# Patch pooling split between VectorE and ScalarE: every second tile of a plane group summed by ScalarE activations, with a second completion semaphore and a new slot schedule

A Trainium2 kernel in raw Bass, reviewed for correctness before it was run.

## The reference

~~~python
import numpy as np
import jax
import jax.numpy as jnp
def _softmax(x, axis=-1):
    return jax.nn.softmax(x, axis=axis)
def _gelu(x):
    return jax.nn.gelu(x, approximate=True)
def _silu(x):
    return jax.nn.silu(x)
def _sigmoid(x):
    return jax.nn.sigmoid(x)
def _layernorm(x, axis=-1, eps=1e-05):
    m = jnp.mean(x, axis=axis, keepdims=True)
    v = jnp.var(x, axis=axis, keepdims=True)
    return (x - m) / jnp.sqrt(v + eps)
def _scatter_add(tgt, idx, src, axis=0):
    return tgt.at[idx].add(src)
def _segment_sum(src, seg, n):
    return jax.ops.segment_sum(src, seg, n)
kernel_name = 'mk_vit_tower_d1_tok_img768_r4_1faef9'
def setup_inputs(seed: int=0):
    np.random.seed(seed)
    _w = jnp.asarray
    def _rec_inputs():
        import jax
        import jax.numpy as jnp
        _rk = jax.random.key(seed)
        x = -0.000147625 + 0.999875 * jax.random.normal(jax.random.fold_in(_rk, 1), (64, 12, 224, 224), jnp.float32)
        return x
    x = _rec_inputs()
    def _L0_tok_setup():
        import jax, jax.numpy as jnp
        import numpy as np
        IMG = 224
        PATCH = 16
        EMBED = 192
        C = 12
        B = 64
        key = jax.random.key(seed)
        k1, k2 = jax.random.split(key)
        x = jax.random.normal(k1, (B, C, IMG, IMG), dtype=jnp.float32)
        channel_weights = jax.random.normal(k2, (C, EMBED), dtype=jnp.float32)
        return {'x': x, 'channel_weights': channel_weights}
    _L0_tok_all = _L0_tok_setup()
    _L0_tok_in = {k: v for k, v in _L0_tok_all.items() if k in ('channel_weights',)}
    del _L0_tok_all
    def _L0_attn_setup():
        import jax, jax.numpy as jnp
        import numpy as np
        key = jax.random.key(seed)
        ks = jax.random.split(key, 4)
        B, S, D = (8, 512, 192)
        lim = (6.0 / (D + D)) ** 0.5
        Z = jax.random.normal(ks[0], (B, S, D), dtype=jnp.float32)
        Wq = jax.random.uniform(ks[1], (D, D), dtype=jnp.float32, minval=-lim, maxval=lim)
        Wk = jax.random.uniform(ks[2], (D, D), dtype=jnp.float32, minval=-lim, maxval=lim)
        Wv = jax.random.uniform(ks[3], (D, D), dtype=jnp.float32, minval=-lim, maxval=lim)
        bq = jnp.zeros((D,), dtype=jnp.float32)
        bk = jnp.zeros((D,), dtype=jnp.float32)
        bv = jnp.zeros((D,), dtype=jnp.float32)
        return {'Z': Z, 'Wq': Wq, 'bq': bq, 'Wk': Wk, 'bk': bk, 'Wv': Wv, 'bv': bv}
    _L0_attn_all = _L0_attn_setup()
    _L0_attn_in = {k: v for k, v in _L0_attn_all.items() if k in ('Wq', 'bq', 'Wk', 'bk', 'Wv', 'bv')}
    del _L0_attn_all
    def _L0_ffn_setup():
        import jax, jax.numpy as jnp
        import numpy as np
        DIM = 192
        NUM_EXPERTS = 4
        NUM_HEADS = 12
        HEAD_DIM = DIM // NUM_HEADS
        MLP_HID = 4 * DIM
        FC1_OUT = MLP_HID + 3 * DIM
        FC2_IN = MLP_HID + DIM
        FC2_OUT = 2 * DIM
        CAP_FACTOR = 0.5
        LN_EPS = 1e-06
        key = jax.random.key(seed)
        ks = jax.random.split(key, 4)
        B, N = (8, 256)
        return {'x': jax.random.normal(ks[0], (B, N, DIM), jnp.float32), 'w_router': jax.random.normal(ks[1], (NUM_EXPERTS, DIM), jnp.float32) * 0.02, 'gamma1': jnp.ones((DIM,), jnp.float32), 'beta1': jnp.zeros((DIM,), jnp.float32), 'w1': jax.random.normal(ks[2], (FC1_OUT, DIM), jnp.float32) * 0.02, 'b1': jnp.zeros((FC1_OUT,), jnp.float32), 'w2': jax.random.normal(ks[3], (FC2_OUT, FC2_IN), jnp.float32) * 0.02, 'b2': jnp.zeros((FC2_OUT,), jnp.float32)}
    _L0_ffn_all = _L0_ffn_setup()
    _L0_ffn_in = {k: v for k, v in _L0_ffn_all.items() if k in ('w_router', 'gamma1', 'beta1', 'w1', 'b1', 'w2', 'b2')}
    del _L0_ffn_all
    return {'x': x, 'L0_tok_channel_weights': _L0_tok_in['channel_weights'], 'L0_attn_Wq': _L0_attn_in['Wq'], 'L0_attn_bq': _L0_attn_in['bq'], 'L0_attn_Wk': _L0_attn_in['Wk'], 'L0_attn_bk': _L0_attn_in['bk'], 'L0_attn_Wv': _L0_attn_in['Wv'], 'L0_attn_bv': _L0_attn_in['bv'], 'L0_ffn_w_router': _L0_ffn_in['w_router'], 'L0_ffn_gamma1': _L0_ffn_in['gamma1'], 'L0_ffn_beta1': _L0_ffn_in['beta1'], 'L0_ffn_w1': _L0_ffn_in['w1'], 'L0_ffn_b1': _L0_ffn_in['b1'], 'L0_ffn_w2': _L0_ffn_in['w2'], 'L0_ffn_b2': _L0_ffn_in['b2']}
def reference(x, L0_tok_channel_weights, L0_attn_Wq, L0_attn_bq, L0_attn_Wk, L0_attn_bk, L0_attn_Wv, L0_attn_bv, L0_ffn_w_router, L0_ffn_gamma1, L0_ffn_beta1, L0_ffn_w1, L0_ffn_b1, L0_ffn_w2, L0_ffn_b2):
    import jax
    import jax.numpy as jnp
    def _L0_tok_ref(x, channel_weights):
        import jax, jax.numpy as jnp
        import numpy as np
        IMG = 224
        PATCH = 16
        EMBED = 192
        C = 12
        B = 64
        Bb, Cc, H, W = x.shape
        K = PATCH
        n = H // K
        pooled = x.reshape(Bb, Cc, n, K, n, K).sum(axis=(3, 5))
        out = jnp.einsum('bcij,ce->bije', pooled, channel_weights)
        return out.reshape(Bb, n * n, EMBED)
    def _L0_attn_ref(Z, Wq, bq, Wk, bk, Wv, bv):
        import jax, jax.numpy as jnp
        import numpy as np
        D = Z.shape[-1]
        scale = 1.0 / D ** 0.5
        Q = jnp.einsum('bsd,ed->bse', Z, Wq) + bq
        K = jnp.einsum('bsd,ed->bse', Z, Wk) + bk
        V = jnp.einsum('bsd,ed->bse', Z, Wv) + bv
        scores = jnp.einsum('bqd,bkd->bqk', Q, K) * scale
        attn = jax.nn.softmax(scores, axis=-1)
        Z_hat = jnp.einsum('bqk,bkd->bqd', attn, V)
        return Z_hat
    def _L0_ffn_ref(x, w_router, gamma1, beta1, w1, b1, w2, b2):
        import jax, jax.numpy as jnp
        import numpy as np
        DIM = 192
        NUM_EXPERTS = 4
        NUM_HEADS = 12
        HEAD_DIM = DIM // NUM_HEADS
        MLP_HID = 4 * DIM
        FC1_OUT = MLP_HID + 3 * DIM
        FC2_IN = MLP_HID + DIM
        FC2_OUT = 2 * DIM
        CAP_FACTOR = 0.5
        LN_EPS = 1e-06
        B, N, C = x.shape
        E = NUM_EXPERTS
        cap = int(CAP_FACTOR * N)
        m = np.array([C // 2 ** (E - 1 - e) for e in range(E)])
        in_mask = (np.arange(C)[None, :] < m[:, None]).astype(np.float32)
        in_mask = jnp.asarray(in_mask)
        out_mask = jnp.concatenate([in_mask, in_mask], axis=-1)
        logits = jnp.einsum('bnc,ec->bne', x, w_router)
        probs = jax.nn.softmax(logits, axis=-1)
        gate, idx = jax.lax.top_k(jnp.swapaxes(probs, 1, 2), cap)
        dispatch = jax.nn.one_hot(idx, N, dtype=x.dtype)
        combine = dispatch * gate[..., None]
        mu = jnp.mean(x, -1, keepdims=True)
        var = jnp.var(x, -1, keepdims=True)
        y = (x - mu) * jax.lax.rsqrt(var + LN_EPS) * gamma1 + beta1
        xg = jnp.einsum('becn,bnd->becd', dispatch, y)
        xg = xg * in_mask[None, :, None, :]
        h = jnp.einsum('becd,fd->becf', xg, w1) + b1
        h = jnp.einsum('becn,becf->bnf', dispatch, h)
        x_mlp, x_qkv = (h[..., :MLP_HID], h[..., MLP_HID:])
        qkv = x_qkv.reshape(B, N, 3, NUM_HEADS, HEAD_DIM).transpose(2, 0, 3, 1, 4)
        q, k, v = (qkv[0], qkv[1], qkv[2])
        scale = HEAD_DIM ** (-0.5)
        attn = jax.nn.softmax(jnp.einsum('bhqd,bhkd->bhqk', q, k) * scale, axis=-1)
        x_attn = jnp.einsum('bhqk,bhkd->bhqd', attn, v)
        x_attn = x_attn.transpose(0, 2, 1, 3).reshape(B, N, C)
        x_mlp = jax.nn.gelu(x_mlp, approximate=False)
        y2 = jnp.concatenate([x_mlp, x_attn], axis=-1)
        yg = jnp.einsum('becn,bnf->becf', dispatch, y2)
        o = jnp.einsum('becf,of->beco', yg, w2) + b2
        o = o * out_mask[None, :, None, :]
        z = jnp.einsum('becn,beco->bno', combine, o)
        x_mlp2, x_attn2 = (z[..., :C], z[..., C:])
        return x + x_mlp2 + x_attn2
    h = _L0_tok_ref(x, L0_tok_channel_weights)
    h = h + _L0_attn_ref(_layernorm(h, axis=-1), L0_attn_Wq, L0_attn_bq, L0_attn_Wk, L0_attn_bk, L0_attn_Wv, L0_attn_bv)
    h = h + _L0_ffn_ref(_layernorm(h, axis=-1), L0_ffn_w_router, L0_ffn_gamma1, L0_ffn_beta1, L0_ffn_w1, L0_ffn_b1, L0_ffn_w2, L0_ffn_b2)
    return h
_drawn_inputs = setup_inputs
def setup_inputs(seed=0):
    import zlib
    import numpy as np
    out = dict(_drawn_inputs(seed))
    spreads = {'L0_attn_bq': (0.0, 0.8),
     'L0_attn_bk': (0.0, 2.0),
     'L0_attn_bv': (0.0, 2.0),
     'L0_ffn_gamma1': (1.0, 0.6),
     'L0_ffn_beta1': (0.0, 0.8),
     'L0_ffn_b1': (0.0, 0.8),
     'L0_ffn_b2': (0.0, 2.0)}
    factors = {'L0_attn_Wq': 8.0,
     'L0_attn_Wk': 8.0,
     'L0_attn_Wv': 8.0,
     'L0_ffn_w_router': 8.0,
     'L0_ffn_w1': 8.0,
     'L0_ffn_w2': 8.0}
    for name, (base, spread) in spreads.items():
        noise = np.random.default_rng([zlib.crc32(name.encode()), seed]).standard_normal(out[name].shape)
        drawn = base * np.exp(spread * noise) if base else spread * noise
        out[name] = jnp.asarray(drawn.astype(out[name].dtype))
    for name, factor in factors.items():
        out[name] = (out[name] * factor).astype(out[name].dtype)
    return out
~~~

## The kernel before

This version passed the check below.

Parts that the change does not touch are left out, as marked.

~~~python
from contextlib import ExitStack
import numpy as np
import concourse.bass as bass
from concourse import mybir
ALU = mybir.AluOpType
ACT = mybir.ActivationFunctionType
AX = mybir.AxisListType
F32 = mybir.dt.float32
F16 = mybir.dt.float16
C, SIDE, PATCH = 12, 224, 16
GRID = SIDE // PATCH
T = GRID * GRID
HT = T // 2
D = 192
DC = D // 2
E = 4
CAP = T // 2
H, DH = 12, 16
HID = 4 * D
F1 = HID + 3 * D
NF = HID // 128
Z = 2 * C + 1
ZS = Z + 1
U = E * ZS
GRP = 8
QUAD = 4
PAIR = 2
TILES = 3
PLANES = PAIR * C // TILES
PP = PLANES * GRID
XROW = PATCH * SIDE
NX = 3
NSTACK = 3
KS = 3 * DH
ODD = 64
MISC = 4
ONE = 1
W_LOADS = 15
W12_LOADS = 5
NP = 8
NRES = 5
REPLACED = -1.0
LATE_W1 = 6
M_PARTS = ((0, HID // 2), (HID // 2, HID), (HID, HID + 2 * D), (HID + 2 * D, F1))
CONST = {}
_at = 0
for _name, _w in (("ident", 128), ("plane", TILES * PAIR * C), ("mask8", 128), ("one13", 128),
                  ("mask4", 4 * 32 + 4 * 5), ("col8", GRP), ("col4", QUAD), ("rep25", 128), ("rep13", 128),
                  ("rep12", 24), ("mask2", 24), ("emask", 2 * E), ("last", U), ("rowsel", GRID), ("half", 16)):
    CONST[_name] = (_at, _w)
    _at += _w
NCONST = _at
def constants():
# ... lines 54 to 59 left out
    put("ident", p == q)
    plane = np.zeros((PP, TILES, PAIR * C))
    for t in range(TILES):
        for r in range(PP):
            plane[r, t, t * PLANES + r // GRID] = 1
    put("plane", plane)
    put("mask8", p // 16 == q // 16)
# ... lines 67 to 74 left out
    put("rep12", (k[None, :] % 12 == np.arange(12)[:, None]))
    put("mask2", k[None, :] // 12 == k[:, None] // 12)
    d = np.arange(DC)[:, None, None] + DC * np.arange(2)[None, :, None]
    put("emask", d < (D >> (E - 1 - np.arange(E)))[None, None, :])
    put("last", (np.arange(U) % ZS == Z)[None, :])
    put("rowsel", p[:PP] % GRID == np.arange(GRID)[None, :])
    put("half", np.full((128, 16), -0.5))
    return c
PIECES = GRID // 2
ROUNDS = -(-CAP // 8)
AHEAD = 3
SETUP_TILES = 3
FC2 = 6
FC2_SLOTS = (0, 3, 6, 7, 8, 9)
MIX_LAG = 5
def pooling(dg, m, at, more=True, turn=1.2, behind=3.5):
    ops = []
    for t in range(TILES):
        for p in range(PIECES):
            slot = at[PIECES * t + p]
            ops.append((slot, ("pool", dg, m, t, p)))
        ops.append((slot + 1, ("own_row", dg, m, t)))
        if more or TILES * m + t + NX < TILES * GRP // PAIR:
            ops.append((slot + 2, ("fetch", dg, m, t)))
    ops += [(slot + behind, ("planes", dg, m)), (slot + behind + turn, ("tok", dg, m))]
    return ops
def steadily(start, pace):
    return [start + pace * k for k in range(TILES * PIECES)]
def cost(table, ops):
    return sum(table.get(op[0], 0) for op in ops if op[0] != "fc2" or table is TENSOR or op[3] == FC2 - 1)
def evenly(plan, count, first, end, quiet=(0, 0)):
    room = [0 if quiet[0] <= k < quiet[1] else max(cost(TENSOR, plan[k]) - cost(VECTOR, plan[k]), 0.05)
            for k in range(first, end)]
    upto = np.concatenate([[0], np.cumsum(room)])
    want = (np.arange(count) + 0.5) / count * upto[-1]
    where = np.searchsorted(upto, want, side="right") - 1
    return [first + int(k) for k in where]
def rounds(plan, dg, at):
    credit, r = 0, 0
    while r < ROUNDS:
        credit = min(credit + max(cost(TENSOR, plan[at]) - cost(VECTOR, plan[at]), 0.65), 2)
        if credit > 0:
            plan[at].append(("choose", dg, r))
# ... lines 118 to 121 left out
def routing(dg, at, wide=0):
    ops = [(at, ("take", dg)), (at + 1, ("norm1_scale", dg))]
    at += wide / 2
    ops += [(at + 3.5, ("norm1", dg)), (at + 4.5, ("norm1_turn", dg)), (at + 5.5, ("norm1_key", dg)),
            (at + 6.5, ("own_image", dg, 0, 0))]
    at += 7.5
# ... lines 128 to 140 left out
    for q in range(GRP // QUAD):
        for k, name in enumerate(("first_mix", "stream", "stream_turn", "stream_norm")):
            ops.append((at + (QUAD + 1) * (q + 1) - 0.5 + (k + 0.3 if k else 0), (name, dg, q)))
    at += 14
    ops += [(at, ("gate_scale", dg)), (at + 2 + wide / 2, ("gate_logits", dg)), (at + 5 + wide, ("gates", dg)),
# ... lines 146 to 157 left out
def prologue():
    front = []
    pieces = TILES * PIECES
    for m in range(GRP // PAIR):
        for slot, op in pooling(0, m, steadily(pieces * m, 1), True, 1.2 if m == GRP // PAIR - 1 else 7, 2.2):
            if op[0] not in ("pool", "fetch") or (op[0] == "pool" and TILES * m + op[3] >= SETUP_TILES) \
                    or (op[0] == "fetch" and TILES * m + op[3] >= SETUP_TILES):
                front.append((slot, op))
    end = pieces * GRP // PAIR + 3
    first, at = routing(0, end)
    front += first + [(at + 0.5 * r, ("choose", 0, r)) for r in range(ROUNDS)]
    front += [(end + 34.5, ("fuse", 0, 0)), (at - 4.5, ("fuse", 0, 1)), (at + 0.2, ("fuse", 0, 2))]
    front += choosing(0, at + 0.5 * ROUNDS + 1)
    front += pooling(1, 0, steadily(end + 9, 0.95))
    late = pooling(1, 1, steadily(end + 29, 0.65))
    front += [(at + 0.5 * ROUNDS + 1.7 + 0.5 * (op[0] == "tok") if op[0] in ("planes", "tok") else slot, op)
              for slot, op in late]
    plan = [in_order(front + turning(0, at + 0.5 * ROUNDS + 3))] + opening(0, False)
    for slot, op in in_slots(pooling(1, AHEAD - 1, steadily(1, 0.24))):
        if op[0] not in ("planes", "tok"):
            plan[min(slot, len(plan) - 1)].append(op)
    return sum(plan, [])
def opening(dg, tail):
    plan = []
# ... lines 182 to 196 left out
                ops += [("norm_turn", dg - 1, last, half) for half in range(2)]
            if i == 2:
                ops.append(("norm_back", dg - 1, last))
            if 2 <= i < 2 + FC2 // 2:
                ops += [("fc2", dg - 1, last, k) for k in range(2 * (i - 2), 2 * (i - 2) + 2)]
        if i == 1:
            ops.append(("values", dg, 0))
        if 1 <= i < 7:
            ops += [("peak", dg, 0, h) for h in range(2 * (i - 1), 2 * (i - 1) + 2)]
        if i == 5:
            ops.append(("shift", dg, 0, 0))
    ops.append(("shift", dg, 0, 1))
    return plan
RESIDUAL = {(0, 5): 0, (0, 8): 1, (1, 5): 2, (1, 8): 3, (2, 5): 4, (2, 8): 5, (3, 11): 6, (4, 2): 7}
TAKE = 22
VECTOR = {"peak": 0.45, "choose": 1.05, "first_max": 0.52, "take": 0.9, "norm1_scale": 0.9, "norm1": 0.8, "shift1": 1,
          "stream": 0.9, "stream_norm": 1.2, "gate_scale": 0.2, "gate_logits": 1.8, "gates": 2, "gate_rows": 0.4,
          "weigh": 0.6, "chosen": 0.3, "spread": 2.2, "project": 1.3, "norm_turn": 0.65, "fc2": 0.75, "gate8": 1.2, "tok": 0.25}
TENSOR = {"peak": 0.19, "score": 0.19, "mix": 0.65, "fc2": 0.89, "hidden": 2, "project": 1.33, "values": 0.66,
          "residual": 0.66, "norm_turn": 0.4, "norm_back": 0.34, "shift": 0.2, "turn_u": 0.18, "planes": 1, "tok": 0.15,
          "first_max": 0.66, "first_exp": 0.66, "first_mix": 0.7, "stream": 0.25, "stream_turn": 0.2,
          "stream_norm": 0.5, "norm1_turn": 0.2, "norm1_key": 0.35, "shift1_turn": 0.2, "shift1_key": 0.35}
def body(pool_next, with_next):
    plan = []
    for i in range(GRP):
        fill = [[] for h in range(H)]
        if i:
            fill[2] = [("shift", 0, i, 1)] + fill[2]
            for half in range(2):
                fill[2 + half] = [("norm_turn", 0, i - 1, half)] + fill[2 + half]
            fill[5] = [("norm_back", 0, i - 1)] + fill[5]
# ... lines 228 to 235 left out
        if i + 2 < GRP:
            fill[3 if i else 0].append(("stack", 0, i + 2))
        if i + 3 < GRP:
            fill[10] = [("project", 0, i + 3)] + fill[10]
        for h in range(H):
# ... lines 241 to 246 left out
            if h in (MIX_LAG, QUAD + MIX_LAG):
                ops.append(("mix", 0, i, h // QUAD - 1))
            if i and h == MIX_LAG - 4:
                ops.append(("mix", 0, i - 1, H // QUAD - 1))
    if not with_next:
        plan.append([("mix", 0, GRP - 1, H // QUAD - 1)])
        plan.append([("norm_turn", 0, GRP - 1, half) for half in range(2)])
        plan.append([("norm_back", 0, GRP - 1)])
        plan.append([("fc2", 0, GRP - 1, k) for k in range(FC2)])
        return sum(plan, [])
    plan += opening(1, True)
    front, at = routing(1, TAKE, 2)
    for slot, op in in_slots(front):
        plan[slot].append(op)
    began = int(at)
    at = rounds(plan, 1, began)
    quiet = (began, at + 4)
    for slot, op in in_slots(choosing(1, at + 2) + turning(1, at + 4.5)):
        plan[slot].append(op)
    pieces = TILES * PIECES
    at = evenly(plan, pieces * (GRP // PAIR - AHEAD), 0, TAKE - 4)
    front = [(2, ("planes", 1, AHEAD - 1)), (4, ("tok", 1, AHEAD - 1))]
    for m in range(AHEAD, GRP // PAIR):
        front += pooling(1, m, at[pieces * (m - AHEAD):], pool_next)
    if pool_next:
        at = evenly(plan, pieces * AHEAD, TAKE + 1, len(plan) - 3, quiet)
        for m in range(AHEAD):
            front += pooling(2, m, at[pieces * m:], behind=5)
    for slot, op in in_slots(front):
        if op[0] in ("planes", "tok") and op[1:] == (2, AHEAD - 1):
            continue
        into = plan[min(slot, len(plan) - 1)]
        peaks_at = [k for k, other in enumerate(into) if other[0] == "peak"]
        into.insert(peaks_at[0] if slot >= H * GRP and peaks_at else len(into), op)
    return sum(plan, [])
def ring_of(op):
    name, key = op[0], op[1:]
    if name == "hidden":
        ks = [("hid", key + (b,)) for b in range(NF // 2)]
        return ks, ks
    if name == "project":
        ks = [("q", key), ("k", key)]
        return ks, ks
# ... lines 290 to 292 left out
    if name == "fc2":
        g, i, k = key
        ks = [("B", (g, i))]
        return (ks if k == 0 else []), (ks if k == FC2 - 1 else [])
    if name in ONE_BANK:
        return [(name, key)], [(name, key)]
    return [], []
ONE_BANK = {"planes", "tok", "norm1_turn", "norm1_key", "first_max", "shift1_turn", "shift1_key", "first_exp",
# ... lines 301 to 320 left out
LINKS = {"take": 2, "norm1_scale": 2, "norm1": 1, "shift1": 2, "stream": 1, "stream_norm": 2, "gate_logits": 5,
         "gates": 5, "gate_rows": 1, "choose": 2, "weigh": 1, "gate8": 5}
def link_count(op):
    if op[0] == "choose" and op[2] == ROUNDS - 1:
        return 4
    return LINKS.get(op[0], 0)
def bass_vit_tower(nc, x, cw, Wq, bq, Wk, bk, Wv, bv, w_router, gamma, beta, w1, b1, w2, b2, consts, out):
    B = x.shape[0]
    NG = B // GRP
    sections = {"pro": prologue(), "loop": body(True, True), "pen": body(False, True), "last": body(False, False)}
    sections["first"] = []
    rings = {s: plan_ring(ops) for s, ops in sections.items()}
    links = {s: sum(link_count(op) for op in ops) for s, ops in sections.items()}
    ctx = ExitStack()
    with ctx:
        def sb(name, shape, dt=F32):
            return ctx.enter_context(nc.sbuf_tensor(name, shape, dt))
        def sem(name):
            return ctx.enter_context(nc.semaphore(name))
        cst = sb("cst", [128, NCONST])
        def const(name, rows=128):
            at, w = CONST[name]
            return cst[0:rows, at:at + w]
        ident = const("ident")
        xt = sb("xt", [PP, NX, XROW])
        psums = sb("psums", [PP, 2, TILES, GRID])
        spread_p = sb("spread_p", [PP, TILES, GRID, GRID])
        planesT = sb("planesT", [PAIR * C, T])
        tok_raw = sb("tok_raw", [HT, GRP // PAIR, 96])
        wtok = sb("wtok", [HT, 2, GRP, C])
        tmp = sb("tmp", [HT, 2, GRP, 26])
        var = sb("var", [HT, 8, 2 * GRP])
        a_tok = sb("a_tok", [HT, 2, GRP, 32])
        x_tok = sb("x_tok", [HT, 2, GRP, 16])
        aT = sb("aT", [128, T])
        tT = sb("tT", [128, T])
        tm = sb("tm", [128, 2, T])
        nm1 = sb("nm1", [HT, 2, GRP])
        P1 = sb("P1", [HT, QUAD, 2, T])
        uT = sb("uT", [128, T])
        xT = uT
        urec = sb("urec", [HT, 2, QUAD])
# ... lines 363 to 374 left out
        UT = sb("UT", [U, GRP, T])
# ... lines 376 to 392 left out
        WR = sb("WR", [128, 148])
        G4 = sb("G4", [128, QUAD, D])
        WI = sb("WI", [2 * C, 48])
        M = sb("M", [U, F1])
        w2T = sb("w2T", [128, NF + 2, D])
        score_ps, peak_ps = (ctx.enter_context(nc.psum_tensor(f"{n_}_ps", [128, 2, 512], F32)) for n_ in ("score", "peak"))
        misc_ps = [ctx.enter_context(nc.psum_tensor(f"misc{b}", [128, 512], F32)) for b in range(MISC)]
        banks = [score_ps[:, 0, :], score_ps[:, 1, :], peak_ps[:, 0, :], peak_ps[:, 1, :]]
        qk_dram = nc.dram_tensor("qk_scratch", (2, 2, 2, 2, DH, H // 2 * T), F16, kind="Internal").ap()
# ... lines 402 to 416 left out
        G = scratch(Z, D)
# ... lines 418 to 429 left out
        RT = sb("RT", [DC, 2, E])
# ... lines 431 to 433 left out
        L = UT[0:DC, :, :].rearrange("p i t -> p (i t)")[:, 3 * 2 * D:3 * 2 * D + 2 * U].rearrange("p (c e z) -> p c e z", c=2, e=E)
# ... lines 435 to 438 left out
        S12 = on_tok[0:C, 1, 2 * ZS:2 * ZS + 24]
        w_in, w12_in = sem("w_in"), sem("w12_in")
        late_full, late_free = sem("late_full"), sem("late_free")
        cst_in = sem("cst_in")
        zeroed = sem("zeroed")
        zeroed_dve = sem("zeroed_dve")
        turn_full, turn_free = sem("turn_full"), sem("turn_free")
        su_dve, su_pe, su_act, g_zero = sem("su_dve"), sem("su_pe"), sem("su_act"), sem("g_zero")
        bias_in = sem("bias_in")
        misc_full = [sem(f"misc_full{s}") for s in range(MISC)]
        misc_free = [sem(f"misc_free{s}") for s in range(MISC)]
        peak_full, peak_free = sem("peak_full"), sem("peak_free")
        score_full, score_free = sem("score_full"), sem("score_free")
        mixed, mixed1 = sem("mixed"), sem("mixed1")
        x_in = [sem(f"x_in{s}") for s in range(NX)]
        pooled, masked = sem("pooled"), sem("masked")
        planes_out = sem("planes_out")
        tokens_out = sem("tokens_out")
        dve_pow, gp_pow = sem("dve_pow"), sem("gp_pow")
        a_ready, aT_ready, tT_ready = sem("a_ready"), sem("aT_ready"), sem("tT_ready")
        tm_ready = sem("tm_ready")
        max1 = sem("max1")
        x_ready = sem("x_ready")
        P1_ready = sem("P1_ready")
        uT_ready = sem("uT_ready")
        z_ready, zT_ready = sem("z_ready"), sem("zT_ready")
        gates_in, gates_exp = sem("gates_in"), sem("gates_exp")
        prob_ready, sel_rows, sel_ready = sem("prob_ready"), sem("sel_rows"), sem("sel_ready")
        u_ready = sem("u_ready")
        UT_ready = sem("UT_ready")
        hid_ready = sem("hid_ready")
# ... lines 470 to 484 left out
        class At:
            def __init__(self, section, g):
                self.section, self.g = section, g
                self.place, self.per = rings[section]
                before = {"first": [], "pro": [], "loop": ["pro"], "pen": ["pro"], "last": ["pro", "pen"]}[section]
                self.turns = {"first": 0, "pro": 0, "loop": g, "pen": NG - 2, "last": NG - 2}[section]
                self.base = [sum(rings[s][1][k] for s in before) for k in range(MISC)]
                self.loop_per = rings["loop"][1]
                self.link_base = sum(links[s] for s in before)
                self.links = 0
            def uses(self, key):
                slot, k = self.place[key]
                return slot, self.turns * self.loop_per[slot] + self.base[slot] + k
            def link_at(self, k):
                return self.turns * links["loop"] + self.link_base + self.links + k
        def run(eng, steps):
            def walk(section, g):
                at = At(section, g)
                for op in sections[section]:
                    if op[0] in steps:
                        steps[op[0]](at, g + op[1], *op[1:])
                    at.links += link_count(op)
            walk("pro", 0)
            for g in range(NG - 2):
                walk("loop", g)
            walk("pen", NG - 2)
            walk("last", NG - 1)
        def x_tile(G_, t):
            first_plane = (G_ * (GRP // PAIR) + t // TILES) * PAIR * C + (t % TILES) * PLANES
            return x.rearrange("b c (i k) w -> (b c i) (k w)", k=PATCH)[bass.ds(first_plane * GRID, PP), :]
        def settled(eng):
            eng.sem_inc(waited, 1)
        turns = []
        for m in range(3):
            turns.append(([(wa_in[:, m, o, DC * c:DC * c + DC], DC * (2 * c + o), DC, DC)
                           for c in range(2) for o in range(2)], wa_T[:, m, :, :].rearrange("p c e -> p (c e)")))
        turns.append(([(wr_in[:, DC * c:DC * c + DC], E * c, E, DC) for c in range(2)],
                      RT[:, :, :].rearrange("p c e -> p (c e)")))
        turns.append(([(cwc[:, DC * c:DC * c + DC], C * c, C, DC) for c in range(2)],
                      cwcT[:, :, C:2 * C]))
        turns.append(([(Gc[:, DC * c:DC * c + DC], Z * c, Z, DC) for c in range(2)],
                      GcT[:, :, :].rearrange("p c e -> p (c e)")))
        NT = len(turns)
        late_turns = []
        for c in range(2):
            for f0 in range(0, 11, 4):
# ... lines 531 to 542 left out
        def _(sp):
# ... lines 544 to 557 left out
            for m, b in enumerate((gamma, beta)):
                for c in range(2):
                    sp.dma_start(gb[:, m, c:c + 1], b[DC * c:DC * c + DC].rearrange("(p a) -> p a", a=1)) \
                        .then_inc(w_in, 16)
            for t in range(NX + 1, NX + SETUP_TILES):
                sp.wait_ge(pooled, t - NX + 1)
                sp.dma_start(xt[:, t % NX, :], x_tile(0, t)).then_inc(x_in[t % NX], 16)
            sp.wait_ge(pooled, TILES * GRP // PAIR - 1)
            sp.dma_start(w1_in[:, 0:10, :], w1[0:1280, :].rearrange("(f p) d -> p f d", p=128)).then_inc(w12_in, 16)
            sp.dma_start(w1_in[0:F1 - 1280, 10, :], w1[1280:F1, :]).then_inc(w12_in, 16)
# ... lines 568 to 609 left out
        def _(pe):
# ... lines 611 to 648 left out
            pe.matmul(banks[1][:, 0:128], const("rep13", 13), A_rep[:, :, :].rearrange("p a b -> p (a b)"),
                      start=True, stop=True).then_inc(su_pe, 1)
            pe.matmul(banks[2][:, 128:276], const("rep25", Z), S_rep[:, :], start=True, stop=True) \
                .then_inc(su_pe, 1)
# ... lines 653 to 658 left out
            def ring(at, *key):
                slot, k = at.uses(key)
                pe.wait_ge(misc_free[slot], k)
                return misc_ps[slot], misc_full[slot]
            def fuse(at, G_, dg, part):
                if part < 2:
                    if part == 0:
# ... lines 666 to 682 left out
                mm.then_inc(su_pe, 1)
            def planes(at, G_, dg, m):
                ps, full = ring(at, "planes", (dg, m))
                pe.wait_ge(masked, 4 * G_ + m + 1)
                for t in range(TILES):
                    mm = pe.matmul(ps[0:PAIR * C, 0:T],
# ... lines 689 to 699 left out
            def turn_x(at, key, ready, n_):
# ... lines 701 to 704 left out
                mm.then_inc(full, 1)
            def norm1_turn(at, G_, dg):
                turn_x(at, ("norm1_turn", (dg,)), a_ready, G_ + 1)
            def norm1_key(at, G_, dg):
                ps, full = ring(at, "norm1_key", (dg,))
                pe.wait_ge(aT_ready, 2 * G_ + 1)
                pe.matmul(ps[:, 0:T], Abd[:, 0, :], aT[:, :], start=True, stop=True).then_inc(full, 1)
            def first_max(at, G_, dg, i):
                ps, full = ring(at, "first_max", (dg, i))
# ... lines 714 to 720 left out
            def shift1_key(at, G_, dg):
                ps, full = ring(at, "shift1_key", (dg,))
                pe.wait_ge(aT_ready, 2 * G_ + 2)
                pe.matmul(ps[:, 0:T], Abd[:, 1, :], xT[:, :], start=True, stop=True).then_inc(full, 1)
            def first_exp(at, G_, dg, i):
                ps, full = ring(at, "first_exp", (dg, i))
# ... lines 727 to 896 left out
        def _(act):
            act.dma_start(xt[:, 0, :], x_tile(0, 0)).then_inc(x_in[0], 16)
            act.wait_ge(w_in, 16 * W_LOADS)
            for t in range(1, NX):
                act.dma_start(xt[:, t, :], x_tile(0, t)).then_inc(x_in[t], 16)
            act.wait_ge(pooled, 1)
            act.dma_start(xt[:, 0, :], x_tile(0, NX)).then_inc(x_in[0], 16)
            for n_, (parts, dst) in enumerate(turns):
                if n_ == NT - 1:
# ... lines 906 to 914 left out
                act.copy(dst, src).then_inc(turn_free, 1)
            def fuse(at, G_, dg, part):
                if part < 2:
                    for n_ in range(LATE_W1 * part, LATE_W1 if part == 0 else len(late_turns)):
                        parts, dst = late_turns[n_]
                        act.wait_ge(late_full, n_ + 1)
# ... lines 921 to 923 left out
                for n4, (f, end) in enumerate(M_PARTS):
                    dst, src = M[:, f:end], banks[n4][0:U, 0:end - f]
                    if f == HID:
                        dst = dst.rearrange("u (m c d h) -> u m c d h", m=2, c=2, d=DH)
                        src = src.rearrange("u (m h c d) -> u m c d h", m=2, c=2, d=DH)
                        act.copy(dst[:, 0], src[:, 0])
                        dst, src = dst[:, 1], src[:, 1]
                    last = act.copy(dst, src)
                last.then_inc(su_act, 1)
            def ring(at, *key):
                slot, k = at.uses(key)
                act.wait_ge(misc_full[slot], k + 1)
                return misc_ps[slot], misc_free[slot]
            def fetch(at, G_, dg, m, t):
                n_ = TILES * m + t
                act.wait_ge(pooled, 12 * G_ + n_ + 1)
                over, n_ = divmod(n_ + NX, TILES * GRP // PAIR)
                act.dma_start(xt[:, n_ % NX, :], x_tile(G_ + over, n_)).then_inc(x_in[n_ % NX], 16)
            def planes(at, G_, dg, m):
                ps, free = ring(at, "planes", (dg, m))
                evac(planesT[:, :], ps[0:PAIR * C, 0:T], free, planes_out, 4 * G_ + m + 1)
            def evac(dst, src, free, ready, n_):
                act.copy(dst, src).then_inc(ready, 1)
                act.wait_ge(ready, n_)
                act.sem_inc(free, 1)
            def norm1_turn(at, G_, dg):
                ps, free = ring(at, "norm1_turn", (dg,))
                evac(aT[:, :], ps[:, 0:T], free, aT_ready, 2 * G_ + 1)
            def norm1_key(at, G_, dg):
                ps, free = ring(at, "norm1_key", (dg,))
                evac(tT[:, :], ps[:, 0:T], free, tT_ready, 2 * G_ + 1)
            def shift1_turn(at, G_, dg):
                ps, free = ring(at, "shift1_turn", (dg,))
                evac(xT[:, :], ps[:, 0:T], free, aT_ready, 2 * G_ + 2)
# ... lines 958 to 979 left out
            def residual(at, G_, dg, i):
                ps, free = ring(at, "residual", (dg, i))
                act.wait_ge(fin_ready, GRP * G_ + max(i - NRES + 1, 0) + ONE)
                for h in range(2):
                    last = act.activation(resid[:, i % NRES, h, :], ps[0:HT, D * h:D * h + D], ACT.Identity,
# ... lines 985 to 1018 left out
                act.wait_ge(score_full, H * n_ + h + 2)
                act.activation(Pb[:, at_:at_ + 2, :, :].rearrange("p s a b -> p s (a b)"), score_ps[0:HT, :, 0:2 * T],
                               ACT.Exp, scale=float(DH) ** -0.5).then_inc(score_free, 1)
            def mix(at, G_, dg, i, c):
                n_ = 3 * (GRP * G_ + i) + c
                slot, k = at.uses(("O", (dg, i, c)))
                act.wait_ge(mixed, QUAD * (n_ + 1))
                act.sem_inc(misc_full[slot], 1)
                act.wait_ge(on_ready, 2 * (GRP * G_ + i) + ONE)
                evac(oT[:, c, :], misc_ps[slot][:, 0:T], misc_free[slot], oT_ready, n_ + 1)
            def norm_back(at, G_, dg, i):
                n_ = GRP * G_ + i
                ps, free = ring(at, "norm_back", (dg, i))
                act.wait_ge(gated, n_ + ONE)
                evac(onT[0:DC, :, :].rearrange("p a b -> p (a b)"), ps[0:DC, 0:2 * T], free, onT_ready, n_ + 1)
            run(act, {"fuse": fuse, "fetch": fetch, "planes": planes, "norm1_turn": norm1_turn,
                      "norm1_key": norm1_key, "shift1_turn": shift1_turn, "shift1_key": shift1_key,
                      "first_exp": first_exp, "first_mix": first_mix, "stream_turn": stream_turn,
                      "gate_logits": gate_exp, "turn_u": turn_u, "residual": residual, "values": values,
                      "hidden": hidden, "project": project, "shift": shift, "score": score, "mix": mix,
                      "norm_back": norm_back})
        @block.vector
        def _(dve):
            def ring(at, *key):
                slot, k_ = at.uses(key)
                dve.wait_ge(misc_full[slot], k_ + 1)
                return misc_ps[slot], misc_free[slot]
            state = [0]
            def chain(at, ins):
                state[0] += 1
                ins.then_inc(link, 1)
                dve.wait_ge(link, at.link_at(state[0]))
            def linked(op, count):
                assert state[0] == count, (op, state[0])
                state[0] = 0
            def pool(at, G_, dg, m, t, p):
                n_ = TILES * m + t
                if p == 0:
                    dve.wait_ge(x_in[n_ % NX], 16 * (TILES * (GRP // PAIR) // NX * G_ + n_ // NX + 1))
                    dve.wait_ge(masked, 4 * G_ + max(m - 1, 0))
                v = xt[:, n_ % NX, :].rearrange("p (k j w) -> p j k w", k=PATCH, w=PATCH)
                last = dve.tensor_reduce(psums[:, m % 2, t, 2 * p:2 * p + 2], v[:, 2 * p:2 * p + 2, :, :],
                                         AX.XY, ALU.add)
                if p == PIECES - 1:
                    last.then_inc(pooled, 1)
            def fuse(at, G_, dg, part):
                if part == 0:
                    dve.wait_ge(w12_in, 16 * W12_LOADS)
# ... lines 1067 to 1071 left out
            def take(at, G_, dg):
                slot, k_ = at.uses(("tok", (dg, GRP // PAIR - 1)))
                dve.wait_ge(misc_free[slot], k_ + 1)
                v = tok_raw[:, :, :].rearrange("p m (h w x) -> p m h w x", h=2, w=2)
                chain(at, dve.tensor_copy(wtok[:, :, :, :].rearrange("p h (m b) c -> p m h (b c)", b=PAIR),
                                          v[:, :, :, 0, :]))
                for h in range(2):
                    last = dve.tensor_copy(z_tok[:, h, :, 0:C].rearrange("p (m b) c -> p m b c", b=PAIR),
                                           v[:, :, h, 1, :].rearrange("p m (b c) -> p m b c", b=PAIR))
                chain(at, last)
                linked("take", 2)
# ... lines 1083 to 1097 left out
            def first_max(at, G_, dg, i):
                ps, free = ring(at, "first_max", (dg, i))
                dve.tensor_reduce(nm1[:, :, i], ps[0:HT, 0:2 * T].rearrange("p (h k) -> p h k", h=2),
                                  AX.X, ALU.max, negate=True).then_inc(free, 1)
            def shift1(at, G_, dg):
                slot, k_ = at.uses(("first_max", (dg, GRP - 1)))
# ... lines 1104 to 1224 left out
            def peak(at, G_, dg, i, h):
# ... lines 1226 to 1229 left out
                dve.tensor_reduce(peaks[:, h // 6, :, :, h % 6 // 2].rearrange("p q s -> p s q"),
                                  peak_ps[0:HT, :, 0:2 * T].rearrange("p s (q k) -> p s q k", q=2),
                                  AX.X, ALU.max, negate=True).then_inc(peak_free, 1)
                if h % 6 == 4:
                    dve.wait_ge(peak_free, n_ + ONE)
# ... lines 1235 to 1289 left out
            dve.tensor_scalar(Gc, G, mean[:, 1:2], None, ALU.subtract).then_inc(su_dve, 1)
            for p in range(PIECES):
                pool(first, 0, 0, 0, 1, p)
            dve.wait_ge(su_pe, 5)
            dve.tensor_copy(A_rep[:, :, 0:13], banks[2][0:13, 0:13].unsqueeze(1).broadcast_to([13, 8, 13]))
# ... lines 1295 to 1309 left out
            last.then_inc(su_dve, 1)
            for p in range(PIECES):
                pool(first, 0, 0, 0, 2, p)
            dve.wait_ge(su_pe, 9)
            done(dve.tensor_tensor(Abd[:, 0, :], banks[1][:, 0:128], const("mask8"), ALU.mult))
# ... lines 1315 to 1320 left out
            dve.tensor_copy(WI[:, 24:48], ident[0:24, 0:24]).then_inc(su_dve, 1)
            run(dve, {"fuse": fuse, "pool": pool, "tok": tok, "take": take, "norm1_scale": norm1_scale, "norm1": norm1,
                      "first_max": first_max, "shift1": shift1, "stream": stream, "stream_norm": stream_norm,
                      "gate_scale": gate_scale, "gate_logits": gate_logits, "gates": gates,
                      "gate_rows": gate_rows, "weigh": weigh, "choose": choose, "chosen": chosen, "spread": spread,
                      "gate8": gates8, "project": project, "peak": peak, "norm_turn": norm_turn, "fc2": fc2})
        @block.gpsimd
        def _(pool_e):
            gp = pool_e
            gp.memset(G, 0.0).then_inc(g_zero, 1)
            gp.memset(ks[ODD // 2:ODD, :, :, :], 1.0)
            gp.memset(ks[ODD + ODD // 2:2 * ODD, :, :, :], 1.0).then_inc(zeroed, 1)
            gp.wait_ge(zeroed, 1)
            gp.wait_ge(cst_in, 16)
            def own_row(at, G_, dg, m, t):
                if t == 0:
                    gp.wait_ge(planes_out, 4 * G_ + m)
                gp.wait_ge(pooled, 12 * G_ + TILES * m + t + 1)
                last = gp.tensor_tensor(
                    spread_p[:, t, :, :],
                    psums[:, m % 2, t, :].unsqueeze(1).broadcast_to([PP, GRID, GRID]),
                    const("rowsel", PP).unsqueeze(2).broadcast_to([PP, GRID, GRID]), ALU.mult)
                if t == TILES - 1:
                    last.then_inc(masked, 1)
            def rsqrt(G_, n_):
                gp.wait_ge(dve_pow, 3 * G_ + n_)
                gp.tensor_tensor(var[:, 2, :], var[:, 1, :], const("half", HT), ALU.pow).then_inc(gp_pow, 1)
            def norm1_scale(at, G_, dg):
                rsqrt(G_, 1)
            def gate_scale(at, G_, dg):
                rsqrt(G_, 2)
            def gate_logits(at, G_, dg):
                rsqrt(G_, 3)
            def own_image(at, G_, dg, i, second):
                if i == 0:
                    gp.wait_ge(tT_ready, 2 * G_ + second + 1)
                if i >= 2:
                    slot, k_ = at.uses((("first_max", "first_exp")[second], (dg, i - 2)))
                    gp.wait_ge(misc_full[slot], k_ + 1)
                settled(gp)
                gp.tensor_scalar(tm[:, i % 2, :], tT[:, :], const("col8")[:, i:i + 1], 1.0, ALU.mult, ALU.mult) \
                    .then_inc(tm_ready, 1)
            def fc2(at, G_, dg, i, k_):
                if k_ == FC2 - 1:
                    n_ = GRP * G_ + i
                    gp.wait_ge(gated, n_ + 1 + ONE)
                    gp.wait_ge(resid_ready, n_ + 1)
                    gp.tensor_tensor(fin[:, i % 2, :, :], fin[:, i % 2, :, :], resid[:, i % NRES, :, :], ALU.add) \
                        .then_inc(fin_ready, 1)
            run(gp, {"own_row": own_row, "norm1_scale": norm1_scale, "gate_scale": gate_scale,
                     "gate_logits": gate_logits, "own_image": own_image, "fc2": fc2})
_INS = ["x", "L0_tok_channel_weights", "L0_attn_Wq", "L0_attn_bq", "L0_attn_Wk", "L0_attn_bk", "L0_attn_Wv",
        "L0_attn_bv", "L0_ffn_w_router", "L0_ffn_gamma1", "L0_ffn_beta1", "L0_ffn_w1", "L0_ffn_b1",
        "L0_ffn_w2", "L0_ffn_b2"]
def kernel(**inputs):
    import concourse.bacc as _bacc
    from concourse.bass_utils import run_bass_kernel_spmd as _run
    nc = _bacc.Bacc("TRN2", target_bir_lowering=False, num_devices=1)
    arrays, args = {}, []
    for name in _INS:
        a = np.ascontiguousarray(inputs[name])
        arrays[f"in_{name}_dram"] = a
        args.append(nc.dram_tensor(f"in_{name}_dram", a.shape, mybir.dt.from_np(a.dtype), kind="ExternalInput").ap())
    arrays["in_consts_dram"] = constants()
    args.append(nc.dram_tensor("in_consts_dram", (128, NCONST), F32, kind="ExternalInput").ap())
    shape = (inputs["x"].shape[0], T, D)
    args.append(nc.dram_tensor("out_0_dram", shape, F32, kind="ExternalOutput").ap())
# ... lines 1388 to 1391 left out
~~~

## The change

The change relieves VectorE by moving the pooling of tile `t == SPLIT` of each pair of images in the steady-state body to ScalarE. There, 14 `Identity` activations per tile, each with `accum_out`, sum one 16x16 window into one column of `psums`. VectorE's remaining 14 pieces per pair are spread over the same slots, and the windows run beside the third tile's pieces. `pooled` is divided into `pooled` and `pooled_act`, and `wait_pooled` picks the semaphore and count for each tile.

~~~diff
--- before.py
+++ after.py
@@ -86,17 +86,24 @@
 SETUP_TILES = 3
 FC2 = 6
 FC2_SLOTS = (0, 3, 6, 7, 8, 9)
 MIX_LAG = 5
-def pooling(dg, m, at, more=True, turn=1.2, behind=3.5):
+def pooling(dg, m, at, more=True, turn=1.2, behind=3.5, split=False):
     ops = []
     for t in range(TILES):
-        for p in range(PIECES):
-            slot = at[PIECES * t + p]
-            ops.append((slot, ("pool", dg, m, t, p)))
+        if split and t == SPLIT:
+            first, until = at[PIECES] + 0.5, at[2 * PIECES - 1] + 1
+            for j in range(GRID):
+                slot = first + (until - first) * j / GRID
+                ops.append((slot, ("window", dg, m, t, j)))
+        else:
+            for p in range(PIECES):
+                slot = at[PIECES * (t - (split and t > SPLIT)) + p]
+                ops.append((slot, ("pool", dg, m, t, p)))
         ops.append((slot + 1, ("own_row", dg, m, t)))
         if more or TILES * m + t + NX < TILES * GRP // PAIR:
             ops.append((slot + 2, ("fetch", dg, m, t)))
+    slot = max(slot, until) if split else slot
     ops += [(slot + behind, ("planes", dg, m)), (slot + behind + turn, ("tok", dg, m))]
     return ops
 def steadily(start, pace):
     return [start + pace * k for k in range(TILES * PIECES)]
@@ -208,8 +215,9 @@
     ops.append(("shift", dg, 0, 1))
     return plan
 RESIDUAL = {(0, 5): 0, (0, 8): 1, (1, 5): 2, (1, 8): 3, (2, 5): 4, (2, 8): 5, (3, 11): 6, (4, 2): 7}
 TAKE = 22
+SPLIT = 1
 VECTOR = {"peak": 0.45, "choose": 1.05, "first_max": 0.52, "take": 0.9, "norm1_scale": 0.9, "norm1": 0.8, "shift1": 1,
           "stream": 0.9, "stream_norm": 1.2, "gate_scale": 0.2, "gate_logits": 1.8, "gates": 2, "gate_rows": 0.4,
           "weigh": 0.6, "chosen": 0.3, "spread": 2.2, "project": 1.3, "norm_turn": 0.65, "fc2": 0.75, "gate8": 1.2, "tok": 0.25}
 TENSOR = {"peak": 0.19, "score": 0.19, "mix": 0.65, "fc2": 0.89, "hidden": 2, "project": 1.33, "values": 0.66,
@@ -262,17 +270,17 @@
     at = rounds(plan, 1, began)
     quiet = (began, at + 4)
     for slot, op in in_slots(choosing(1, at + 2) + turning(1, at + 4.5)):
         plan[slot].append(op)
-    pieces = TILES * PIECES
+    pieces = (TILES - 1) * PIECES
     at = evenly(plan, pieces * (GRP // PAIR - AHEAD), 0, TAKE - 4)
     front = [(2, ("planes", 1, AHEAD - 1)), (4, ("tok", 1, AHEAD - 1))]
     for m in range(AHEAD, GRP // PAIR):
-        front += pooling(1, m, at[pieces * (m - AHEAD):], pool_next)
+        front += pooling(1, m, at[pieces * (m - AHEAD):], pool_next, split=True)
     if pool_next:
         at = evenly(plan, pieces * AHEAD, TAKE + 1, len(plan) - 3, quiet)
         for m in range(AHEAD):
-            front += pooling(2, m, at[pieces * m:], behind=5)
+            front += pooling(2, m, at[pieces * m:], behind=5, split=True)
     for slot, op in in_slots(front):
         if op[0] in ("planes", "tok") and op[1:] == (2, AHEAD - 1):
             continue
         into = plan[min(slot, len(plan) - 1)]
@@ -343,8 +351,9 @@
             return cst[0:rows, at:at + w]
         ident = const("ident")
         xt = sb("xt", [PP, NX, XROW])
         psums = sb("psums", [PP, 2, TILES, GRID])
+        spent = sb("spent", [PP, PATCH, PATCH])
         spread_p = sb("spread_p", [PP, TILES, GRID, GRID])
         planesT = sb("planesT", [PAIR * C, T])
         tok_raw = sb("tok_raw", [HT, GRP // PAIR, 96])
         wtok = sb("wtok", [HT, 2, GRP, C])
@@ -450,9 +459,9 @@
         peak_full, peak_free = sem("peak_full"), sem("peak_free")
         score_full, score_free = sem("score_full"), sem("score_free")
         mixed, mixed1 = sem("mixed"), sem("mixed1")
         x_in = [sem(f"x_in{s}") for s in range(NX)]
-        pooled, masked = sem("pooled"), sem("masked")
+        pooled, pooled_act, masked = sem("pooled"), sem("pooled_act"), sem("masked")
         planes_out = sem("planes_out")
         tokens_out = sem("tokens_out")
         dve_pow, gp_pow = sem("dve_pow"), sem("gp_pow")
         a_ready, aT_ready, tT_ready = sem("a_ready"), sem("aT_ready"), sem("tT_ready")
@@ -511,8 +520,18 @@
             walk("last", NG - 1)
         def x_tile(G_, t):
             first_plane = (G_ * (GRP // PAIR) + t // TILES) * PAIR * C + (t % TILES) * PLANES
             return x.rearrange("b c (i k) w -> (b c i) (k w)", k=PATCH)[bass.ds(first_plane * GRID, PP), :]
+        def windowed(G_, n_):
+            return n_ % TILES == SPLIT and (G_ > 1 or (G_ == 1 and n_ >= TILES * AHEAD))
+        def done_by(act_too, G_, n_):
+            per = TILES * GRP // PAIR
+            return sum(windowed(*divmod(k, per)) == act_too for k in range(per * G_ + n_ + 1))
+        def wait_pooled(eng, G_, n_):
+            if windowed(G_, n_):
+                eng.wait_ge(pooled_act, done_by(True, G_, n_))
+            else:
+                eng.wait_ge(pooled, done_by(False, G_, n_))
         def settled(eng):
             eng.sem_inc(waited, 1)
         turns = []
         for m in range(3):
@@ -935,11 +954,21 @@
                 act.wait_ge(misc_full[slot], k + 1)
                 return misc_ps[slot], misc_free[slot]
             def fetch(at, G_, dg, m, t):
                 n_ = TILES * m + t
-                act.wait_ge(pooled, 12 * G_ + n_ + 1)
+                wait_pooled(act, G_, n_)
                 over, n_ = divmod(n_ + NX, TILES * GRP // PAIR)
                 act.dma_start(xt[:, n_ % NX, :], x_tile(G_ + over, n_)).then_inc(x_in[n_ % NX], 16)
+            def window(at, G_, dg, m, t, j):
+                n_ = TILES * m + t
+                if j == 0:
+                    act.wait_ge(x_in[n_ % NX], 16 * (TILES * (GRP // PAIR) // NX * G_ + n_ // NX + 1))
+                    act.wait_ge(masked, 4 * G_ + max(m - 1, 0))
+                v = xt[:, n_ % NX, :].rearrange("p (k j w) -> p j k w", k=PATCH, w=PATCH)
+                last = act.activation(spent[:, :, :], v[:, j, :, :], ACT.Identity,
+                                      accum_out=psums[:, m % 2, t, j:j + 1])
+                if j == GRID - 1:
+                    last.then_inc(pooled_act, 1)
             def planes(at, G_, dg, m):
                 ps, free = ring(at, "planes", (dg, m))
                 evac(planesT[:, :], ps[0:PAIR * C, 0:T], free, planes_out, 4 * G_ + m + 1)
             def evac(dst, src, free, ready, n_):
@@ -1030,9 +1059,9 @@
                 n_ = GRP * G_ + i
                 ps, free = ring(at, "norm_back", (dg, i))
                 act.wait_ge(gated, n_ + ONE)
                 evac(onT[0:DC, :, :].rearrange("p a b -> p (a b)"), ps[0:DC, 0:2 * T], free, onT_ready, n_ + 1)
-            run(act, {"fuse": fuse, "fetch": fetch, "planes": planes, "norm1_turn": norm1_turn,
+            run(act, {"fuse": fuse, "window": window, "fetch": fetch, "planes": planes, "norm1_turn": norm1_turn,
                       "norm1_key": norm1_key, "shift1_turn": shift1_turn, "shift1_key": shift1_key,
                       "first_exp": first_exp, "first_mix": first_mix, "stream_turn": stream_turn,
                       "gate_logits": gate_exp, "turn_u": turn_u, "residual": residual, "values": values,
                       "hidden": hidden, "project": project, "shift": shift, "score": score, "mix": mix,
@@ -1334,9 +1363,9 @@
             gp.wait_ge(cst_in, 16)
             def own_row(at, G_, dg, m, t):
                 if t == 0:
                     gp.wait_ge(planes_out, 4 * G_ + m)
-                gp.wait_ge(pooled, 12 * G_ + TILES * m + t + 1)
+                wait_pooled(gp, G_, TILES * m + t)
                 last = gp.tensor_tensor(
                     spread_p[:, t, :, :],
                     psums[:, m % 2, t, :].unsqueeze(1).broadcast_to([PP, GRID, GRID]),
                     const("rowsel", PP).unsqueeze(2).broadcast_to([PP, GRID, GRID]), ALU.mult)
~~~

## The check

The check is the build for the chip, then a run in the instruction-level simulator with its race detector on. The run must end, and the outputs must be finite and agree with the reference within bounds. The ways it can end:

A. it passes
B. a data race: two accesses to the same memory (SBUF, PSUM or DRAM) that nothing orders, a PSUM bank conflict among them
C. a semaphore race: a wait that different increments can meet, or an increment or clear that is not ordered with a wait and can change what the wait sees
D. deadlock or hang: instructions wait on each other for ever, whether the build finds the cycle, the simulator stops, or the run times out
E. NaN or inf turns up in an output or on the way
F. wrong values: finite, but they differ from the reference by more than the check allows
G. a read of memory that was never written or still holds another tile's data, or an access out of bounds
H. the build refuses the kernel: no space, an operand or instruction that the hardware rules do not allow, or a check of the builder such as low-precision accumulation
I. the chip stops the program with an error

## The review, before the run

**Counts.** `pooled` has VectorE as its only incrementer and `pooled_act` only ScalarE. `windowed` is true for G=1 from tile 9 and for every later group. That matches the `split=True` calls: (g+1, m=3) and (g+2, m=0..2). `done_by` counts tiles in global order, and each engine finishes its own tiles in that order. For example, `fetch` of (1, tile 7) waits for `pooled` 20, which is right. The setup waits on `pooled` lie in G=0 and are unchanged. Safe.

**xt and psums.** Slot `n_ % NX` equals `t`, and `x_in` counts are as before. `fetch` of a windowed tile waits for ScalarE's own last window before the DMA overwrites it. A window waits `masked >= 4*G_ + max(m-1, 0)`, the same guard VectorE uses. Safe as long as `masked` means that all three rows are done.

**Shapes and numerics.** `v[:, j]` is [112,16,16], matching `spent`, and `accum_out` is [112,1] fp32. `Identity` is already used in `residual`, and the Trainium skill's ScalarE page lists the accumulator as an ordinary output. `spent` is only ever written, and by one in-order engine. Write-after-write there is a small doubt.

**own_row order (least trusted).** `masked` is raised only by `if t == TILES - 1`, so it assumes that gpsimd runs t=0, 1, 2 in order. PE's `planes` reads all three `spread_p[:, t]` behind that single wait.
- With S = at[13] - at[7], the last window sits at at[13] + 1 - (S+0.5)/14.
- `own_row` t=1 sits one slot later, at at[13] + 2 - (S+0.5)/14.
- `own_row` t=2 sits at at[13] + 1.
- For S below 13.5, t=2 therefore has the smaller time. With S near 8 the two are about at[13]+1.0 and at[13]+1.4.

If `in_slots` (not shown) sorts by the fractional time before truncating, gpsimd runs t=2 first and raises `masked` before it writes `spread_p[:, 1]`. PE's `planes` then reads that row with nothing ordering it against the gpsimd write. If `in_slots` only truncates and keeps list order, both land in bucket at[13]+1 with t=1 first, and this is safe. No later gpsimd increment seems to reach PE in the three slots before `planes`.

**take against tok.** `evenly(plan, 14, 0, TAKE - 4)` places pieces in slots 0..17.
- Slot 17 (image 1, h=5) holds a `mix`, a `norm_back` and probably a `residual`. Its room is about 1.6 of roughly 7, far above the 0.5/14 needed for the last piece to land there. So at[13] = 17 and `until` = 18.
- `slot = max(slot, until)` gives 18, `planes` lands at 21.5 and `tok` at 22.7, which truncates to 22.
- Before the change `tok` was at 17 + 4.7 = 21.7, which truncates to 21.
- `take` is at TAKE = 22. The routing operations are appended to `plan[22]` before `front` is, and below slot 96 `front` inserts at `len(into)`.

VectorE therefore meets `take` before `tok(1, 3)`. `take` waits `misc_free[slot] >= k_ + 1` for exactly that tok use. Only VectorE's own `tok` step, later in its queue, can free that bank. VectorE stops for good in the first body trip, even if the own_row order is benign.

**Which shows first.** If the rows are swapped, `planes(1, 3)` at slot 21 runs on PE before the stall at slot 22 exhausts all progress. A happens-before detector then reports the data race first. If the rows are not swapped, the stall is the first failure. Fractional offsets used throughout the schedule make a sort by time inside `in_slots` somewhat more likely than plain truncation.

**Other deadlock paths.** Fetch of (m-1, t) precedes the pooling of (m, t) by about eight pieces, several slots. The window waits on `masked` refer to rows well earlier in the plan. Fine.

Chances: A 3%, B 51%, C 1%, D 41%, E 0.5%, F 1.5%, G 0.5%, H 1%, I 0.5%.

Forecast: B

## The result

The version failed with a data race.

~~~text
RaceCondition: Single-core race (core 0)
WRITE(spent) without proper synchronization with prior op WRITE(spent) which is Activation instruction #127, but this WRITE is only synchronized with Activation instructions through #125.
Prior Instruction I-13658 : ACT Activation wait:S[masked]>=6 out=[dt.float32@spent_set:[[256, 112], [1, 256]], dt.float32@psums_set+56:[[84, 112], [1, 1]]] in=[dt.float32@xt_set+3584:[[10752, 112], [224, 16], [1, 16]], 0, 1, 0] func=ActivationFunctionType.Identity 
Current Instruction I-13659 : ACT Activation out=[dt.float32@spent_set:[[256, 112], [1, 256]], dt.float32@psums_set+57:[[84, 112], [1, 1]]] in=[dt.float32@xt_set+3600:[[10752, 112], [224, 16], [1, 16]], 0, 1, 0] func=ActivationFunctionType.Identity 
~~~

## The repair

A later version passed the same check. Against the failing version:

~~~diff
--- before.py
+++ after.py
@@ -81,31 +81,32 @@
     put("half", np.full((128, 16), -0.5))
     return c
 PIECES = GRID // 2
 ROUNDS = -(-CAP // 8)
 AHEAD = 3
 SETUP_TILES = 3
 FC2 = 6
 FC2_SLOTS = (0, 3, 6, 7, 8, 9)
 MIX_LAG = 5
-def pooling(dg, m, at, more=True, turn=1.2, behind=3.5, split=False):
-    ops = []
+def pooling(dg, m, at, more=True, turn=1.2, behind=3, split=False):
+    ops, row = [], 0
     for t in range(TILES):
         if split and t == SPLIT:
-            first, until = at[PIECES] + 0.5, at[2 * PIECES - 1] + 1
+            first, until = at[PIECES] + 0.5, at[2 * PIECES - 1] + 0.4
             for j in range(GRID):
                 slot = first + (until - first) * j / GRID
                 ops.append((slot, ("window", dg, m, t, j)))
         else:
             for p in range(PIECES):
                 slot = at[PIECES * (t - (split and t > SPLIT)) + p]
                 ops.append((slot, ("pool", dg, m, t, p)))
-        ops.append((slot + 1, ("own_row", dg, m, t)))
+        row = max(slot + 1, row + 0.1)
+        ops.append((row, ("own_row", dg, m, t)))
         if more or TILES * m + t + NX < TILES * GRP // PAIR:
             ops.append((slot + 2, ("fetch", dg, m, t)))
     slot = max(slot, until) if split else slot
     ops += [(slot + behind, ("planes", dg, m)), (slot + behind + turn, ("tok", dg, m))]
     return ops
 def steadily(start, pace):
     return [start + pace * k for k in range(TILES * PIECES)]
 def cost(table, ops):
     return sum(table.get(op[0], 0) for op in ops if op[0] != "fc2" or table is TENSOR or op[3] == FC2 - 1)
@@ -346,19 +347,19 @@
         def sem(name):
             return ctx.enter_context(nc.semaphore(name))
         cst = sb("cst", [128, NCONST])
         def const(name, rows=128):
             at, w = CONST[name]
             return cst[0:rows, at:at + w]
         ident = const("ident")
         xt = sb("xt", [PP, NX, XROW])
         psums = sb("psums", [PP, 2, TILES, GRID])
-        spent = sb("spent", [PP, PATCH, PATCH])
+        spent = sb("spent", [PP, GRID, PATCH, PATCH])
         spread_p = sb("spread_p", [PP, TILES, GRID, GRID])
         planesT = sb("planesT", [PAIR * C, T])
         tok_raw = sb("tok_raw", [HT, GRP // PAIR, 96])
         wtok = sb("wtok", [HT, 2, GRP, C])
         tmp = sb("tmp", [HT, 2, GRP, 26])
         var = sb("var", [HT, 8, 2 * GRP])
         a_tok = sb("a_tok", [HT, 2, GRP, 32])
         x_tok = sb("x_tok", [HT, 2, GRP, 16])
         aT = sb("aT", [128, T])
@@ -957,20 +958,21 @@
                 n_ = TILES * m + t
                 wait_pooled(act, G_, n_)
                 over, n_ = divmod(n_ + NX, TILES * GRP // PAIR)
                 act.dma_start(xt[:, n_ % NX, :], x_tile(G_ + over, n_)).then_inc(x_in[n_ % NX], 16)
             def window(at, G_, dg, m, t, j):
                 n_ = TILES * m + t
                 if j == 0:
                     act.wait_ge(x_in[n_ % NX], 16 * (TILES * (GRP // PAIR) // NX * G_ + n_ // NX + 1))
                     act.wait_ge(masked, 4 * G_ + max(m - 1, 0))
+                    act.wait_ge(pooled_act, done_by(True, G_, n_) - 1)
                 v = xt[:, n_ % NX, :].rearrange("p (k j w) -> p j k w", k=PATCH, w=PATCH)
-                last = act.activation(spent[:, :, :], v[:, j, :, :], ACT.Identity,
+                last = act.activation(spent[:, j, :, :], v[:, j, :, :], ACT.Identity,
                                       accum_out=psums[:, m % 2, t, j:j + 1])
                 if j == GRID - 1:
                     last.then_inc(pooled_act, 1)
             def planes(at, G_, dg, m):
                 ps, free = ring(at, "planes", (dg, m))
                 evac(planesT[:, :], ps[0:PAIR * C, 0:T], free, planes_out, 4 * G_ + m + 1)
             def evac(dst, src, free, ready, n_):
                 act.copy(dst, src).then_inc(ready, 1)
                 act.wait_ge(ready, n_)
~~~

## Which parts matter

Each of these was run through the same check:

- only the part of the repair at lines 90 to 94 (from `def pooling(dg, m, at, more=True, turn=1.2, behind=3.5, split=False):`) of the failing version: failed with a data race, as before
- only the part of the repair at lines 355 to 355 (from `spent = sb("spent", [PP, PATCH, PATCH])`) of the failing version: was refused by the build ("AssertionError: activation free size mismatch: AP[0] has 3584 elements per partition, AP[1] has 256 elements per partition /   line 1063, in _: run(act, {"fuse": fuse, "window": window, "fetch": fetch, "planes": planes, "norm1_turn": norm1_turn, /   line 518, in run: walk("loop", g)")
- only the part of the repair at lines 966 to 967 (from `v = xt[:, n_ % NX, :].rearrange("p (k j w) -> p j k w", k=PATCH, w=PAT`) of the failing version: was refused by the build ("IndexError: too many indices for AP: access pattern is 3-dimensional, but 4 were indexed /   line 1064, in _: run(act, {"fuse": fuse, "window": window, "fetch": fetch, "planes": planes, "norm1_turn": norm1_turn, /   line 518, in run: walk("loop", g)")
- the repair without its part at lines 102 to 102 (from `ops.append((slot + 1, ("own_row", dg, m, t)))`) of the failing version: failed with a data race ("RaceCondition: Single-core race (core 0) / READ(spread_p) without proper synchronization with prior op WRITE(spread_p) which is Pool instruction #51, but this READ is only synchronized with Pool instructions through #50. / Prior Instruction I-24352 :  PL TensorTensor wait:S[pooled_act]>=1 out=[dt.float32@spread_p_set+196:[[588, 112], [1, 196]]] in=[dt.float32@psums_set+56:[[84, 112], [0, 14], [1, 14]], dt.float32@cst_set+1032:[[1062, 112], [1, 14], [0, 14]]] op=AluOpType.mult ")
- the repair without its part at lines 355 to 355 (from `spent = sb("spent", [PP, PATCH, PATCH])`) of the failing version: was refused by the build ("IndexError: too many indices for AP: access pattern is 3-dimensional, but 4 were indexed /   line 1065, in _: run(act, {"fuse": fuse, "window": window, "fetch": fetch, "planes": planes, "norm1_turn": norm1_turn, /   line 519, in run: walk("loop", g)")
- the repair without its part at lines 966 to 967 (from `v = xt[:, n_ % NX, :].rearrange("p (k j w) -> p j k w", k=PATCH, w=PAT`) of the failing version: was refused by the build ("AssertionError: activation free size mismatch: AP[0] has 3584 elements per partition, AP[1] has 256 elements per partition /   line 1064, in _: run(act, {"fuse": fuse, "window": window, "fetch": fetch, "planes": planes, "norm1_turn": norm1_turn, /   line 519, in run: walk("loop", g)")

## Why

**The reported race.** The change allocates one scratch tile, `spent = sb("spent", [PP, PATCH, PATCH])`. Each of the 14 windows of a tile writes all of it through `act.activation(spent[:, :, :], v[:, j, :, :], ACT.Identity,`. Only the `accum_out` column is wanted.

Only `j == 0` waits, and only `j == GRID - 1` increments `pooled_act`. The step itself has no semaphore that joins one window to the next.

The tool's two instructions can be identified.
- `wait:S[masked]>=6` equals `4 * G_ + max(m - 1, 0)` for G_=1, m=3.
- `psums_set+56` is 42·(m%2) + 14·t + j with m%2=1, t=1, j=0. `+57` is j=1.
- `xt_set+3584` is slot 1, since n_=10 and 10 % 3 = 1. `+3600` is 16 elements further, the next window.

So I-13658 and I-13659 are the first two windows of the first tile given to ScalarE. Their numbers are adjacent and the second carries no wait. Both write `spent_set` over the same 112 × 256 elements. The detector does not take issue order on ScalarE as ordering between these two writes, so it reports the second. The `psums` columns are disjoint and are not in dispute.

**What removes it.** `spent` becomes `[PP, GRID, PATCH, PATCH]` and the activation writes `spent[:, j, :, :]`, so the windows of one tile no longer overlap. Reuse of a region by the next windowed tile is ordered by `act.wait_ge(pooled_act, done_by(True, G_, n_) - 1)`. The overlap itself is gone, so this cures the race. Either half without the other is refused by the build for shape reasons, so those four runs show only that the two halves belong together.

The new wait sits in the same part as `spent[:, j, :, :]` and was not run alone. `fetch` already makes ScalarE wait on its own `pooled_act` count, so the new wait may repeat an existing order.

**A second race in the same version.** The repair without `row = max(slot + 1, row + 0.1)` still fails, now on `spread_p`. The unordered write is `spread_p_set+196`, which is row t=1, with `wait:S[pooled_act]>=1`, the first windowed tile again.

`own_row` raises `masked` only at `t == TILES - 1`, yet row 2 was queued before row 1. The reader is therefore ordered through Pool #50 while row 1's write is #51.

Let S = at[13] − at[7]. In that run row 1 sits at at[13] + 1.4 − (S − 0.1)/14 and row 2 at at[13] + 1. Both fall in one slot if row 1 comes second, so `in_slots` must order by fractional time, which needs S ≤ 5. In the failing version row 1 sits at at[13] + 2 − (S + 0.5)/14, later still. The swap should therefore be present there too, hidden behind the `spent` report. The failing version with only `spent` mended was not run. The `row` line makes the times rise with t and cures the swap.

**The remaining lines.** `behind=3` and `at[2 * PIECES - 1] + 0.4` do nothing for the reported race: alone they failed as before. They do move `tok` of (1, 3). If at[13] is 17, it goes from 22.7 to 21.6, that is from slot 22, behind `take`, to slot 21, before it. `take` waits for the bank that `tok` frees, so the failing version may also hold a hang. No run leaves out only these lines, and the step that frees the bank is in lines not printed, so that is not settled.

The evidence also does not say why the detector's bound is #125 rather than #126.

## On a chip

The reported overlap itself should do no harm, because `spent` appears only as the discarded output of `window` and nothing in the change reads it; this rests on the code, and on the Trainium skill's TensorE page, which lists ScalarE's queue as strict FIFO. The second race would matter: PE could read row 1 of `spread_p` before gpsimd has written it and so use old sums. No chip run is shown.

## The review in hindsight

The letter was right, but the first report came from a place the review had set aside as a small doubt. The step was: "`spent` is only ever written, and by one in-order engine. Write-after-write there is a small doubt." It leaned on queue order on one engine to order its writes. Elsewhere the kernel shows a habit of not taking issue for completion: `evac` follows `act.copy(dst, src).then_inc(ready, 1)` with `act.wait_ge(ready, n_)` on the same engine, and VectorE's `chain` waits on `link` after its own instruction. Fourteen activations into the whole of `spent[:, :, :]` with no wait of the step's own between them break that habit.

The place it trusted least, the order of `own_row`, was a fault too, by the times worked out under Why. The repair without its `row` line failed on `spread_p` as the review described, and that run settles the question about `in_slots` that the review left open.

The claim that VectorE "stops for good" at `take` fits the retimed schedule of the repair but was not run. It rests on at[13] = 17, which the review estimated.

## What to carry to other kernels

When work moves to an instruction whose main output is thrown away, treat the discard tile as a real buffer: check that repeated full writes from ScalarE or VectorE have separate regions, or a wait or an explicit drain between them, reuse of a region included, even if nothing reads them. The detector here did not accept same-engine issue order for two overlapping writes. When a schedule places steps by computed times and only the last step raises the semaphore, work out the times and check that the last step stays last.
